# A change to a kernel

A Trainium2 kernel in raw Bass. Each change is traced through the code before it is run; then its result is given, and at the end why.

## The inputs

The reference program's inputs, by name, type and shape:

~~~text
x: float32 [8, 512, 256]
cond_256: float32 [8, 64]
cond_64: float32 [8, 64]
mask_SxS_bk1: bool [512, 512]
L0_cond_Wq: float32 [256, 256]
L0_cond_Wk: float32 [256, 256]
L0_cond_Wv: float32 [256, 256]
L0_cond_Wo: float32 [256, 256]
L0_cond_rms_scale: float32 [256]
L0_cond_Wc: float32 [512, 64]
L0_cond_bc: float32 [512]
L1_cond_rms_w: float32 [256]
L1_cond_wg_W: float32 [256, 8]
L1_cond_wg_b: float32 [8]
L1_cond_gg_W: float32 [64, 8]
L1_cond_gg_b: float32 [8]
L1_cond_W1: float32 [8, 256, 512]
L1_cond_b1: float32 [8, 512]
L1_cond_W2: float32 [8, 512, 512]
L1_cond_b2: float32 [8, 512]
L1_cond_W3: float32 [8, 512, 256]
L1_cond_b3: float32 [8, 256]
L2_cond_input_basis: float32 [64, 256]
L2_cond_mode_to_rank: float32 [64, 64]
L2_cond_output_basis: float32 [64, 256]
L3_cond_q_right: float32 [4, 64]
L3_cond_spectral_gate: float32 [1, 1, 1, 64]
~~~

## The kernel

This version passes the check below. Parts that the changes do not touch are left out, as marked.

~~~python
import numpy as np
from contextlib import ExitStack
import concourse.bass as bass
import concourse.mybir as mybir
F32 = mybir.dt.float32
F32R = mybir.dt.float32r
BF16 = mybir.dt.bfloat16
U8 = mybir.dt.uint8
I32 = mybir.dt.int32
U32 = mybir.dt.uint32
ALU = mybir.AluOpType
ACT = mybir.ActivationFunctionType
AX = mybir.AxisListType
P = 128
B, S, E = 8, 512, 256
H = 16
D = E // H
C = 64
NX = 8
M = 512
KT = E // P
ST = S // P
NT = B * ST
GH = 4
NG = H // GH
GROUPS = B * NG
# ... lines 27 to 31 left out
TW = 256
TT = TW // P
TOPK = 2
NTILES = B * S * TOPK // TW + NX - 1
# ... lines 36 to 38 left out
RW = E + 2
KB = 64
# ... lines 41 to 49 stand in the diff
        for event in events:
            n += step
            self.value[event] = n
    def at(self, event):
        return self.sem, self.value[event]
class Count:
    def __init__(self, sem, stages):
        self.sem, self.value, self.n, total = sem, {}, 0, 0
        for stage, steps in stages:
            total += steps
            self.value[stage] = total
    def at(self, stage, before=0):
        return self.sem, self.value[stage] - before
class Queue:
    def __init__(self, engine):
        self.engine, self.seen = engine, {}
    def wait_ge(self, sem, value):
        if value > self.seen.get(sem.name, 0):
            self.seen[sem.name] = value
            self.engine.wait_ge(sem, value)
def chain(b, out):
    last = b == B - 1
    out.append(("residual", b))
    for _ in range(0 if last else 6):
        yield
    out.append(("normalised", b))
    for _ in range(0 if last else 8):
# ... lines 77 to 85 left out
    for _ in range(0 if last else 4):
# ... lines 87 to 105 left out
    for _ in range(0 if last else 4):
# ... lines 107 to 158 left out
def attention_order(out, side):
# ... lines 160 to 166 left out
    def work_off():
        step = todo.pop(0)
        if step[0] == "chain":
            chains.append(chain(step[1], out))
        else:
# ... lines 172 to 177 stand in the diff
            todo += project_steps(b + 1)
        if i == 1:
# ... lines 180 to 184 left out
        for k in range(ST):
# ... lines 186 to 196 left out
                    chains.pop(0)
            if k == 1 and 0 <= i - 3 < GROUPS:
# ... lines 199 to 204 stand in the diff
    while todo:
        work_off()
    for rest in chains:
        for n, _ in enumerate(rest):
# ... lines 209 to 266 stand in the diff
            out.append(("turn", j + 2))
    add_output(NTILES - 1, TT - 1)
# ... lines 269 to 287 left out
def _build(nc, ctx, d, out):
    V, A, G, T = nc.vector, nc.scalar, nc.gpsimd, nc.tensor
    first, second, third = [], [], []
# ... lines 291 to 306 left out
    order = first + second + third
    phase = ExitStack()
    def sb(name, shape, dt=F32):
        return phase.enter_context(nc.sbuf_tensor(name, shape, dt))
    def lasting(name, shape, dt=F32):
        return ctx.enter_context(nc.sbuf_tensor(name, shape, dt))
# ... lines 313 to 329 stand in the diff
    xw = [sb(f"xw{i}", [P, ST, RW]) for i in range(TOPK)]
    x1T = sb("x1T", [P, KT, S])
    wg = sb("wg", [P, KT, NX])
    rmsw = sb("rmsw", [P, KT])
# ... lines 334 to 341 stand in the diff
    logits = sb("logits", [P, ST + 1, NX])
# ... lines 343 to 346 left out
    tbi = sb("tbi", [P, NX], I32)
# ... lines 348 to 353 stand in the diff
    mneg = sb("mneg", [P, 2, ST, S], BF16)
    most = sb("most", [P, ST, S], BF16)
    xT = [sb(f"xT{i}", [P, KT, S]) for i in range(2)]
# ... lines 357 to 364 stand in the diff
    rowmax = [sb(f"rowmax{i}", [P, GH, ST]) for i in range(2)]
# ... lines 366 to 372 stand in the diff
    osb = sb("osb", [P, ST, E])
# ... lines 374 to 377 left out
    wc = sb("wc", [C + 1, 2 * E])
# ... lines 379 to 410 stand in the diff
    def signal(name, events, step=1):
        return Signal(sem(name), events, step)
    def of(name):
        return stages(order, name)
# ... lines 415 to 429 left out
    multiplied = [signal(f"multiplied{n}", of(f"layer{n}")) for n in (1, 2, 3)]
# ... lines 431 to 439 left out
    x1T_ready = signal("x1T_ready", of("turn_x1"))
    logits_ready = signal("logits_ready", of("gate"))
    gate_exped = signal("gate_exped", of("gate_exp"))
    ranks_ready = signal("ranks_ready", of("place"))
# ... lines 444 to 451 stand in the diff
    x2T_high = signal("x2T_high", of("turn_x2"))
# ... lines 453 to 457 left out
    normal = Count(sem("normal"), [(at, 3 + at[0] % 2) for at in of("normalise")])
    squares = Count(sem("squares"), [(s, 4 if s[0] == "residual" else 1) for s in order if s[0] in ("residual", "square_x1")])
    scaled = Count(sem("scaled"), [(at, ST) for at in of("normalised")])
    PICKS = {"gate_max": 1, "gate_norm": 2, "pick": 2, "picked": 2, "index": 1}
    gate_dve = Count(sem("gate_dve"), [(s, PICKS[s[0]]) for s in order if s[0] in PICKS])
# ... lines 463 to 465 left out
    MATRIX = {"gram": 2, "eliminate": 3, "orthogonalise": 1 + 1 + 4 * BETA + 5, "norm": 3, "root": 1 + 4 * BETA, "unit": 1,
# ... lines 467 to 475 stand in the diff
    summed = signal("summed", of("last"))
# ... lines 477 to 479 left out
    max_split = Count(sem("max_split"), [(at, 5) for at in of("split_maxima")])
# ... lines 481 to 487 stand in the diff
    dma_cond, dma_wo, dma_small, dma_pad = sem("dma_cond"), sem("dma_wo"), sem("dma_small"), sem("dma_pad")
# ... lines 489 to 492 left out
    dma_mrow = [sem(f"dma_mrow{i}") for i in range(2)]
# ... lines 494 to 509 stand in the diff
    misc_users = [s for s in first if s[0] in misc_stages]
    misc_place = {s: n for n, s in enumerate(misc_users)}
# ... lines 512 to 518 left out
    outs_place = {at: n for n, at in enumerate(of("layer3"))}
    def evicted(step):
        name, *at = step
        at = tuple(at)
# ... lines 523 to 529 stand in the diff
        return bank[6 + n % 2], n >= 2 and evicted(misc_users[n - 2])
    def turns_bank(step):
        n = turns_place[step]
        return bank[6 + n % 2], n >= 2 and evicted(turns_users[n - 2])
    def side_bank(step):
        return misc_bank(step) if step in misc_place else turns_bank(step)
    def hidden_bank(step):
        n = hidden_place[step]
# ... lines 538 to 548 stand in the diff
        return col_scored.at((b * NG + NG - 1, ST - 1, GH - 1))
    def weighed_all(gi):
        return weighed.at((gi, ST - 1))
    n_rev, n_base, n_tok, n_lost, n_tile = 0, NX, 2 * NX, 2 * NX + NT, 2 * NX + NT + 1
    rev, first_row = flts[:, n_rev:n_rev + NX], flts[:, n_base:n_base + NX]
# ... lines 554 to 566 left out
        for _ in range(BETA):
# ... lines 568 to 587 left out
    def attention_done(queue):
        queue.wait_ge(*max_found.at((LAST_GROUP, GH - 1, ST - 1)))
        queue.wait_ge(*weighed_all(LAST_GROUP))
        queue.wait_ge(*normal.at((LAST_GROUP,)))
        queue.wait_ge(*counted.at((B - 1,)))
        queue.wait_ge(*gate_pool.at(("index", B - 1, TOPK - 1)))
        queue.wait_ge(tables, N_TABLE)
        for k in range(TOPK):
            queue.wait_ge(dma_scatter[k], 16 * ST * B)
        queue.wait_ge(dma_x1, 16 * B)
# ... lines 598 to 603 stand in the diff
        def load_x(b):
            if b >= 2:
                sp.wait_ge(*v_projected.at((b - 2, ST - 1)))
            start(xT[b % 2][:, :, :], xT_dram[:, b * S:(b + 1) * S].rearrange("(k p) s -> p k s", p=P)).then_inc(dma_x[b % 2], 16)
        def load_xin(b):
            if b >= 2:
                sp.wait_ge(*rooted.at(("normalised", b - 2)))
                sp.wait_ge(*rows_second.at((b - 2,)))
# ... lines 612 to 619 left out
        for name, *at in first:
# ... lines 621 to 656 left out
            elif name == "prepare":
                sp.wait_ge(constants_made, CONSTANTS)
                start(routed[NULL_ROW:NULL_ROW + TW, :].rearrange("(t p) c -> p t c", p=P), empty[:, :, :]).then_inc(dma_pad, 16)
                start(x2_dram[B * S:, :].rearrange("(t p) c -> p t c", p=P), empty[:, :, 0:E]).then_inc(dma_pad, 16)
            elif name == "maxima_rows":
                gi, = at
                b = gi // NG
                sp.wait_ge(*max_rows.at((gi,)))
                if b >= 2:
                    sp.wait_ge(*last_col(b - 2))
# ... lines 667 to 672 stand in the diff
            elif name == "normalised":
                b, = at
                sp.wait_ge(*rooted.at(("normalised", b)))
                start(x2_dram[b * S:(b + 1) * S, :].rearrange("(j p) e -> p j e", p=P), xw[0][:, :, 0:E]).then_inc(dma_x1, 16)
                if b + 2 < B:
                    load_xin(b + 2)
        sp.wait_ge(tables, N_TABLE)
        sp.wait_ge(dma_small, 16 * N_SMALL)
# ... lines 681 to 700 stand in the diff
                if j >= NS:
                    sp.wait_ge(dma_add, 16 * TT * (j - NS + 1))
# ... lines 703 to 714 stand in the diff
                start(scratch[1][:, E:E + QD], d["gate"].unsqueeze(0).to_broadcast([P, QD])).then_inc(dma_quat, 16)
            elif name == "fetch_x2":
                b, = at
                sp.wait_ge(dma_add, 16 * TT * NTILES)
                sp.wait_ge(*matrix.at(("basis_done",)))
                if b >= NL:
                    sp.wait_ge(*summed.at((b - NL, ST - 1)))
                start(x2b[b % NL][:, :, :], x2_dram[b * S:(b + 1) * S, :].rearrange("(j p) e -> p j e", p=P)).then_inc(dma_x2[b % NL], 16)
# ... lines 723 to 728 left out
    def tensor_program(engine):
        pe = Queue(engine)
        def take(bank_and_signal):
            ps, freed = bank_and_signal
# ... lines 733 to 735 left out
        def products(ps, weights, factors):
            for k, (w, x) in enumerate(zip(weights, factors)):
                for n, (p, q) in enumerate(((0, 0), (0, 1), (1, 0))):
                    product = T.matmul(ps, w[p], x[q], start=(k == 0 and n == 0), stop=(k == len(weights) - 1 and n == 2))
            return product
# ... lines 741 to 765 left out
        for step in first:
# ... lines 767 to 883 left out
        for step in second:
            name, *at = step
            if name == "turn":
                j, = at
                ps = take(turns_bank(step))
                pe.wait_ge(dma_rows[j % NS], 16 * (j // NS + 1))
                for k in range(KT):
                    for tt in range(TT):
                        product = T.transpose(ps[:, k * TW + tt * P:k * TW + (tt + 1) * P],
                                              rows[j % NS][:, tt, k * P:(k + 1) * P], ident[:, :])
                product.then_inc(rows_turned.sem, 1)
# ... lines 895 to 925 stand in the diff
            name, *at = step
            if name == "turn_x2":
                b, k = at
                ps = take(turns_bank(step))
                pe.wait_ge(dma_x2[b % NL], 16 * (b // NL + 1))
# ... lines 931 to 941 left out
    def scalar_program(engine):
        act = Queue(engine)
        for step in first:
            name, *at = step
            if name == "project":
                b, qk, half = at
                n = project_place[b, qk, half]
                ps, _ = misc_bank(step)
# ... lines 950 to 955 left out
            elif name == "project_v":
                b, st = at
                ps, _ = misc_bank(step)
# ... lines 959 to 963 left out
            elif name == "prepare":
                act.wait_ge(dma_cond, 16 * N_COND)
                A.activation(condw[:, 1], condw[:, 0], ACT.Exp, scale=-1.0).then_inc(cond_exped.sem, 1)
            elif name == "modulation":
                b, = at
                ps, _ = misc_bank(step)
                act.wait_ge(*modulated.at((b,)))
# ... lines 971 to 976 stand in the diff
                act.wait_ge(*max_turned.at((gi,)))
                if gi >= 2:
                    act.wait_ge(dma_mrow[gi % 2], 16 * GH * (gi // 2))
                A.activation(mrow[gi % 2][:, :], ps[0:GH * PARTS, :], ACT.Copy).then_inc(max_rows.sem, 1)
# ... lines 981 to 987 left out
            elif name == "project_o":
                b, st = at
                ps, _ = misc_bank(step)
# ... lines 991 to 997 left out
            elif name == "turn_x1":
                b, k = at
                ps, _ = misc_bank(step)
# ... lines 1001 to 1004 left out
            elif name == "logits":
                b, = at
                ps, _ = misc_bank(("gate", b))
# ... lines 1008 to 1016 left out
            elif name == "ranks":
                b, = at
                ps, _ = misc_bank(("place", b))
# ... lines 1020 to 1026 left out
        for x in range(0, NX, 2):
            row = nc.scalar.value_load(table[0:1, 2 * NTILES + x:2 * NTILES + x + 1], min_val=0, max_val=NULL_ROW - TW)
            nc.scalar.dma_start(routed[bass.ds(row, TW), :].rearrange("(t p) c -> p t c", p=P), empty[:, :, :]).then_inc(pads_scalar, 16)
        attention_done(act)
        for step in second:
            name, *at = step
            if name == "turn":
# ... lines 1034 to 1061 stand in the diff
                A.activation(yout[j % 2][:, tt], yout[j % 2][:, tt], ACT.Copy,
                             scale=rows[j % NS][:, tt, E:E + 1]).then_inc(y_scaled.sem, 1)
            elif name == "mixed":
                b, = at
                ps, _ = side_bank(step)
# ... lines 1067 to 1070 left out
        for step in third:
            name, *at = step
            if name == "turn_x2":
                b, k = at
                ps, _ = turns_bank(step)
# ... lines 1076 to 1087 left out
    def vector_program(engine):
# ... lines 1089 to 1100 left out
        def side_stage(step):
# ... lines 1102 to 1105 left out
            gate, norm = scratch[1][:, E:E + QD], scratch[1][:, E + QD:E + 2 * QD]
# ... lines 1107 to 1113 left out
            if name == "gram":
                ps, _ = side_bank(step)
# ... lines 1116 to 1119 left out
            elif name == "eliminate":
                j, = at
                ps, _ = side_bank(step)
# ... lines 1123 to 1185 left out
            elif name == "combined":
                b, = at
                ps, _ = side_bank(step)
# ... lines 1189 to 1191 left out
        for step in first:
# ... lines 1193 to 1221 left out
            elif name == "modulation":
                b, = at
                ps, _ = misc_bank(step)
# ... lines 1225 to 1323 left out
        def v(op, *args, **kw):
            if table_n[0]:
                dve.wait_ge(tables, table_n[0])
            op(*args, **kw).then_inc(tables, 1)
            table_n[0] += 1
# ... lines 1329 to 1332 left out
        counts = run[(B - 1) % 2][:, ST, :]
# ... lines 1334 to 1338 left out
        for n, width in enumerate((1, 2, 4)):
            v(V.tensor_copy, tb[:, 2 + n, 0:width], tb[:, 1 + n, 0:width])
            v(V.tensor_tensor, tb[:, 2 + n, width:], tb[:, 1 + n, width:], tb[:, 1 + n, :NX - width], ALU.add)
        end, base = tb[:, 4], tb[:, 5]
        v(V.tensor_tensor, base, end, tb[:, 0], ALU.subtract)
        expert, left8, first_tile, chunk, used = (tv[:, n] for n in range(5))
# ... lines 1345 to 1350 left out
        v(V.tensor_tensor, chunk, tile_no, first_tile, ALU.subtract)
        v(V.tensor_scalar, used, expert, float(NX), float(TW), ALU.is_lt, ALU.mult)
# ... lines 1353 to 1393 stand in the diff
        for step in third:
# ... lines 1395 to 1404 left out
            elif name == "last":
                b, st = at
                ps, _ = hidden_bank(step)
# ... lines 1408 to 1412 left out
    def gpsimd_program(engine):
# ... lines 1414 to 1418 left out
        def constant(op, *args, **kw):
            if made[0]:
                pool.wait_ge(constants_made, made[0])
            op(*args, **kw).then_inc(constants_made, 1)
            made[0] += 1
        G.memset(ident[:, :], 0.0).then_inc(ident_made, 1)
        pool.wait_ge(ident_made, 1)
        G.affine_select(out=ident[:, :], in_=ident[:, :], compare_op=ALU.not_equal, fill=1.0, base=0, pattern=[[-1, P]],
                        channel_multiplier=1).then_inc(ident_made, 1)
        for step in first:
# ... lines 1429 to 1435 left out
            elif name == "constants":
# ... lines 1437 to 1440 left out
                constant(G.memset, condS[C:C + 1, :], 1.0)
                constant(G.iota, ints[:, n_rev:n_rev + NX], [[-1, NX]], base=NX, channel_multiplier=0)
# ... lines 1443 to 1449 stand in the diff
                constant(G.memset, ones[:, :], 1.0)
                constant(G.memset, run[1][:, ST, :], 0.0)
                constant(G.affine_select, out=upper[:, :], in_=ones[:, :], compare_op=ALU.is_gt, fill=0.0, base=0,
                         pattern=[[1, P]], channel_multiplier=-1)
                constant(G.memset, below[:, :], -1.0)
# ... lines 1455 to 1460 stand in the diff
                done = max_split.value[gi,] - 5
# ... lines 1462 to 1558 left out
                                     xw[k][:, st, :], None).then_inc(dma_scatter[k], 16)
# ... lines 1560 to 1578 stand in the diff
    block.sync(sync_program)
# ... lines 1580 to 1583 left out
def kernel(**inputs):
# ... lines 1585 to 1588 left out
    x = a["x"].reshape(B * S, E)
# ... lines 1590 to 1595 stand in the diff
        "WqT": a["L0_cond_Wq"].T, "WkT": a["L0_cond_Wk"].T, "WvT": a["L0_cond_Wv"].T, "WoT": a["L0_cond_Wo"].T,
# ... lines 1597 to 1604 stand in the diff
    }
# ... lines 1606 to 1612 left out
~~~

## The check

Each version is built for the chip and then run in the instruction-level simulator with its race detector on. The run must end, and the outputs must be finite and agree with the reference within bounds. A version can fail by a data race, a semaphore race, a deadlock, NaN or inf, wrong values, a read of memory that it has not written, or a refusal by the build. The simulator fills memory that was never written with NaN and refuses most reads of bytes that still belong to an earlier tile.

## Change 1, to the kernel above

~~~diff
--- before.py
+++ after.py
@@ -41,9 +41,14 @@
 BETA = 3
 HT = M // P
 CW = 512
-NR, NS, NL = 2, 5, 4
+NS, NL = 5, 4
 QD = E // 4
 W_COLS = ((0, KT * M), (KT * M, (KT + HT) * M), ((KT + HT) * M, (KT + HT) * M + HT * E))
+W_ALL = W_COLS[2][1]
+B_ALL = 2 * HT + E
+CHUNKS = NX * W_ALL // CW
+CHUNKS_IN_GROUP = 2
+FIRST_HALF = (NTILES + 1) // 2
 class Signal:
     def __init__(self, sem, events, step=1):
         self.sem, self.value, n = sem, {}, 0
@@ -172,6 +177,8 @@
             out.append(step)
     out.extend(project_steps(0) + value_steps(0))
     out.append(("constants",))
+    for c in range(CHUNKS_IN_GROUP):
+        out.append(("fetch_chunk", c))
     for i in range(GROUPS + 4):
         b = i // NG
         if (i == 2 or i % NG == 0 and i) and b + 1 < B:
@@ -199,6 +206,16 @@
                 out.append(("normalise", i - 3))
             if k == 2 and 0 <= i - 1 < GROUPS:
                 out.append(("maxima_rows", i - 1))
+            for c in range(CHUNKS_IN_GROUP):
+                n = (i - 2) * CHUNKS_IN_GROUP + c
+                if k == 0 and 0 <= n < CHUNKS:
+                    out.append(("split_chunk", n))
+                if k == 3 and 0 <= n < CHUNKS:
+                    out.append(("store_chunk", n))
+                    if n + CHUNKS_IN_GROUP < CHUNKS:
+                        out.append(("fetch_chunk", n + CHUNKS_IN_GROUP))
+            if k == 3 and i == GROUPS - NG // 2:
+                out.append(("first_weights",))
             for _ in range(2 if len(todo) > 12 else 1):
                 if todo:
                     work_off()
@@ -209,58 +226,51 @@
             if n % 2:
                 next(side)
 def expert_order(out, side):
-    def fetch_weights(layer, j):
+    def fetch(layer, j):
         if j < NTILES:
             out.append(("fetch_weights", layer, j))
     def fetch_rows(j):
         if j < NTILES:
             out.append(("fetch_rows", j))
-    def split(layer, j, c):
-        if j < NTILES:
-            out.append(("split", layer, j, c))
-            if (c + 1) * CW == W_COLS[layer][1] - W_COLS[layer][0]:
-                fetch_weights(layer, j + NR)
     def add_output(j, tt):
         if j >= 0:
             out.append(("add", j, tt))
             if tt == TT - 1:
                 fetch_rows(j + NS)
     fetch_rows(0)
-    for layer in (1, 2):
-        fetch_weights(layer, 0)
-    fetch_rows(1)
-    for layer in range(3):
-        fetch_weights(layer, 1)
-    for j in range(2, NS):
+    for j in range(2):
+        for layer in range(3):
+            fetch(layer, j)
+        out.append(("fetch_biases", j))
+        fetch_rows(j + 1)
+    for j in range(3, NS):
         fetch_rows(j)
     out.append(("quaternions",))
     out.append(("turn", 0))
-    split(0, 0, 0)
-    split(0, 0, 1)
     for m in range(HT):
         out.append(("layer1", 0, m))
-        split(1, 0, m)
-    for c in range(2):
-        split(2, 0, c)
-        split(0, 1, c)
+    fetch(0, 2)
     out.append(("turn", 1))
     for j in range(NTILES):
         for m in range(HT):
             out.append(("layer2", j, m))
-            split(1, j + 1, m)
             if m == 1:
                 next(side, None)
+        fetch(1, j + 2)
         add_output(j - 1, TT - 1)
         for m in range(HT):
             if j + 1 < NTILES:
                 out.append(("layer1", j + 1, m))
-            split(2 - m // 2 * 2, j + 1 + m // 2, m % 2)
             if m == 0:
                 next(side, None)
+        fetch(0, j + 3)
         for tt in range(TT):
             out.append(("layer3", j, tt))
             if tt == 0:
                 next(side, None)
+        fetch(2, j + 2)
+        if j + 2 < NTILES:
+            out.append(("fetch_biases", j + 2))
         for tt in range(TT - 1):
             add_output(j, tt)
         if j + 2 < NTILES:
@@ -313,17 +323,18 @@
     bank = [ctx.enter_context(nc.psum_tensor(f"bank{i}", [P, 512], F32)) for i in range(8)]
     ident = lasting("ident", [P, P])
     empty = lasting("empty", [P, TT, RW])
-    table = lasting("table", [P, 2 * NTILES + NX], I32)
+    table = lasting("table", [P, 3 * NTILES + NX], I32)
     mtrT = lasting("mtrT", [KB, KB])
     obm = lasting("obm", [KB, E])
     basis = lasting("basis", [KB, E])
-    quat = lasting("quat", [P, KT, E])
     cond_cols = lasting("cond_cols", [C, 2, B])
     below = lasting("below", [KB, KB])
     elim = lasting("elim", [KB, 2 * KB])
     raw = lasting("raw", [KB, 2, KB])
     pivot = lasting("pivot", [KB, 8])
-    stacks0 = [lasting(f"{n}0", [P, H, S], BF16) for n in ("qst", "kst")]
+    with nc.sbuf_tensor("stacks0", [P, 2, H, S], BF16) as stacks0:
+        pass
+    w0 = lasting("w0", [P, 2, W_ALL], F32R)
     identb = sb("identb", [P, P], BF16)
     upper = sb("upper", [P, P], BF16)
     ones = sb("ones", [P, P], BF16)
@@ -334,8 +345,8 @@
     ggw = sb("ggw", [C + 2, NX])
     condR = sb("condR", [C + 2, B])
     newton = sb("newton", [P, 4, ST])
-    ints = sb("ints", [P, 2 * NX + NT + 1 + NTILES], I32)
-    flts = sb("flts", [P, 2 * NX + NT + 1 + NTILES])
+    ints = sb("ints", [P, 2 * NX + NT + 1 + 2 * FIRST_HALF], I32)
+    flts = sb("flts", [P, 2 * NX + NT + 1 + 2 * FIRST_HALF])
     gt = sb("gt", [P, 8, ST, NX])
     gs = sb("gs", [P, 8, ST])
     cnt = sb("cnt", [P, ST, NX], BF16)
@@ -348,6 +359,7 @@
     x1T_flat = x1T[:, :, :].rearrange("p k s -> p (k s)")
     tj = x1T_flat[:, 0:2 * NTILES * NX].rearrange("p (a t x) -> p a t x", a=2, x=NX)
     tv = x1T_flat[:, 2 * NTILES * NX:(2 * NX + 6) * NTILES].rearrange("p (a t) -> p a t", a=6)
+    loaded = x1T_flat[:, (2 * NX + 6) * NTILES:(2 * NX + 7) * NTILES + 2]
     wqk = sb("wqk", [P, 2, KT, E])
     wv = sb("wv", [P, KT, E])
     wo = sb("wo", [P, NG // 2, E])
@@ -357,8 +369,8 @@
     xin = [sb(f"xin{i}", [P, ST, E]) for i in range(2)]
     parts = [sb(f"parts{i}", [P, 2, PARTS, S], BF16) for i in range(2)]
     rest = [sb(f"rest{i}", [P, S]) for i in range(2)]
-    qst = [stacks0[0], sb("qst1", [P, H, S], BF16)]
-    kst = [stacks0[1], sb("kst1", [P, H, S], BF16)]
+    qst = [stacks0[:, 0], sb("qst1", [P, H, S], BF16)]
+    kst = [stacks0[:, 1], sb("kst1", [P, H, S], BF16)]
     vaug = [sb(f"vaug{i}", [P, ST, H, 32]) for i in range(2)]
     junk = [sb(f"junk{i}", [P, S], BF16) for i in range(2)]
     squared = [sb(f"squared{i}", [P, E], BF16) for i in range(2)]
@@ -366,7 +378,7 @@
     negm = [sb(f"negm{i}", [P, 2, GH, ST]) for i in range(2)]
     m3 = [sb(f"m3_{i}", [P, ST, GH, PARTS], BF16) for i in range(2)]
     mrow = [sb(f"mrow{i}", [GH * PARTS, S], BF16) for i in range(2)]
-    pt = [sb(f"pt{i}", [P, S]) for i in range(11)]
+    pt = [sb(f"pt{i}", [P, S]) for i in range(8)]
     turned = [sb(f"turned{i}", [P, 16, 32]) for i in range(2)]
     rden = [sb(f"rden{i}", [P, 16]) for i in range(2)]
     oT = [sb(f"oT{i}", [P, NG // 2, S]) for i in range(2)]
@@ -379,32 +391,30 @@
     rmsb = sb("rmsb", [P, E])
     gain = [sb(f"gain{i}", [P, E]) for i in range(2)]
     shift = [sb(f"shift{i}", [P, E]) for i in range(2)]
+    w_parts = [sb(f"w_parts{i}", [P, 2, CW], F32R) for i in range(CHUNKS_IN_GROUP)]
     phase.close()
-    stacked = [a[:, :, :].rearrange("p h s -> p (h s)").bitcast(F32) for a in stacks0]
-    raw_w = [[stacked[i][:, a:b] for i in range(NR)] for a, b in W_COLS]
-    w_hi = [sb(f"w_hi{i}", [P, W_COLS[2][1]], F32R) for i in range(2)]
-    w_lo = [sb(f"w_lo{i}", [P, W_COLS[2][1]], F32R) for i in range(2)]
-    bias = [sb(f"bias{i}", [P, 2 * HT]) for i in range(NS)]
-    bias3 = [sb(f"bias3_{i}", [P, E]) for i in range(NS)]
+    w = [w0, sb("w1", [P, 2, W_ALL], F32R)]
+    biases = [sb(f"biases{i}", [P, B_ALL]) for i in range(2)]
     rows = [sb(f"rows{i}", [P, TT, RW]) for i in range(NS)]
     full = [sb(f"full{i}", [P, TW]) for i in range(4)]
-    fullT = sb("fullT", [P, KT * TW])
     rowsT = [[sb(f"rowsT{i}_{n}", [P, KT, TW], F32R) for n in range(2)] for i in range(2)]
     hid1 = [[sb(f"hid1_{i}_{n}", [P, HT, TW], F32R) for n in range(2)] for i in range(2)]
     hid2 = [[sb(f"hid2_{i}_{n}", [P, HT, TW], F32R) for n in range(2)] for i in range(2)]
     yout = [sb(f"yout{i}", [P, TT, E]) for i in range(2)]
+    quat = sb("quat", [P, KT, E])
     ab = [sb(f"ab{i}", [P, KT, E]) for i in range(B)]
     rcob = [sb(f"rcob{i}", [KB, 2, E]) for i in range(2)]
     x2b = [sb(f"x2b{i}", [P, ST, E]) for i in range(NL)]
+    x2T = [sb(f"x2T{i}", [P, KT, S]) for i in range(2)]
+    fin = [sb(f"fin{i}", [P, ST, E]) for i in range(2)]
     ctx.enter_context(phase)
     scratch = [x2b[i // 2][:, i % 2 * 2:i % 2 * 2 + 2].rearrange("p s e -> p (s e)") for i in range(2 * NL)]
-    x2T = [raw_w[1][i][:, 0:KT * S].rearrange("p (k s) -> p k s", k=KT) for i in range(NR)]
-    fin = [raw_w[1][i][:, KT * S:].rearrange("p (s e) -> p s e", s=ST) for i in range(NR)]
-    x2T_hi, x2T_lo = ([w[i][:, 0:KT * S].rearrange("p (k s) -> p k s", k=KT) for i in range(2)] for w in (w_hi, w_lo))
-    ab_hi, ab_lo = ([w[i][:, KT * S:KT * (S + E)] for i in range(2)] for w in (w_hi, w_lo))
+    x2T_hi, x2T_lo = ([w[i][:, n, 0:KT * S].rearrange("p (k s) -> p k s", k=KT) for i in range(2)] for n in range(2))
+    ab_hi, ab_lo = ([w[i][:, n, KT * S:KT * (S + E)] for i in range(2)] for n in range(2))
     x_dram, xT_dram = d["x"], d["xT"]
     split_dram = nc.dram_tensor("split_parts", (B, 2, PARTS, H // 8 * P, S), BF16, kind="Internal").ap()
     x2_dram = nc.dram_tensor("x2", (B * S + TW, E), F32, kind="Internal").ap()
+    split_weights = nc.dram_tensor("split_weights", (NX, P, 2, W_ALL), U32, kind="Internal").ap()
     routed = nc.dram_tensor("routed", (LOST_ROW + P, RW), F32, kind="Internal").ap()
     def sem(name):
         return ctx.enter_context(nc.semaphore(name))
@@ -444,8 +454,8 @@
     cond_exped = signal("cond_exped", [()])
     pads_scalar = sem("pads_scalar")
     mixed_ready = signal("mixed_ready", of("mixed"))
-    full_rows = signal("full_rows", of("turn"))
-    w_high = signal("w_high", of("split"))
+    rows_high = signal("rows_high", of("turn"))
+    w_high = signal("w_high", of("split_chunk"))
     activated = signal("activated", [(n, *at) for s, *at in order for n in (1, 2) if s == f"layer{n}"])
     y_scaled = signal("y_scaled", of("layer3"))
     x2T_whole = signal("x2T_whole", of("turn_x2"))
@@ -467,9 +477,9 @@
               "gate_quat": 1, "right": 4, "left": 2, "spread": 4, "basis_copy": 1, "basis_quat": 5, "basis_done": 1,
               "ranked": 1, "combined": 1}
     matrix = Count(sem("matrix"), [(s, MATRIX[s[0]] - (s[0] == "left" and s[2] == 0)) for s in order if s[0] in MATRIX])
-    rows_split = Count(sem("rows_split"), [(at, 2) for at in of("turn")])
-    w_low = signal("w_low", of("split"))
-    hidden_high = signal("hidden_high", [(n, *at) for s, *at in order for n in (1, 2) if s == f"layer{n}"])
+    rows_split = signal("rows_split", of("turn"))
+    rectified = signal("rectified", [(n, *at) for s, *at in order for n in (1, 2) if s == f"layer{n}"])
+    hidden_low = signal("hidden_low", [(n, *at) for s, *at in order for n in (1, 2) if s == f"layer{n}"])
     y_biased = signal("y_biased", of("layer3"))
     x2T_low = signal("x2T_low", of("turn_x2"))
     ab_low = signal("ab_low", [(b,) for b in range(B)])
@@ -481,7 +491,7 @@
     rows_second = signal("rows_second", of("normalised"))
     CHOICE = {"logits": 2, "gate_max": 1, "gate_norm": 1, "pick": 3, "picked": 2, "count": 1, "ranks": 7, "slot": 1, "index": 3}
     gate_pool = Count(sem("gate_pool"), [(s, CHOICE[s[0]] - 2 * (s[0] == "picked" and s[2] > 0)) for s in order if s[0] in CHOICE])
-    hidden_low = signal("hidden_low", [(n, *at) for s, *at in order for n in (1, 2) if s == f"layer{n}"])
+    w_low = signal("w_low", of("split_chunk"))
     ROOTED = {"residual": 2 + 1 + 4 * BETA, "normalised": 1, "root_x1": 2 + 4 * BETA}
     rooted = Count(sem("rooted"), [(s, ROOTED[s[0]]) for s in order if s[0] in ROOTED])
     dma_w, dma_wv, dma_masks = sem("dma_weights"), sem("dma_value_weights"), sem("dma_masks")
@@ -494,16 +504,19 @@
     dma_x1 = sem("dma_residual")
     dma_scatter = [sem(f"dma_scatter{i}") for i in range(TOPK)]
     pads_sync = sem("pads_sync")
-    dma_w3 = [[sem(f"dma_w{n}_{i}") for i in range(NR)] for n in range(3)]
+    dma_chunk = [sem(f"dma_chunk{i}") for i in range(CHUNKS_IN_GROUP)]
+    dma_split = [sem(f"dma_split{i}") for i in range(CHUNKS_IN_GROUP)]
+    dma_layer = [[sem(f"dma_layer{n}_{i}") for i in range(2)] for n in range(3)]
+    dma_biases = [sem(f"dma_biases{i}") for i in range(2)]
     dma_rows = [sem(f"dma_rows{i}") for i in range(NS)]
-    dma_bias = [sem(f"dma_bias{i}") for i in range(NS)]
     dma_add = sem("dma_add")
     dma_quat = sem("dma_quat")
     dma_x2 = [sem(f"dma_x2_{i}") for i in range(NL)]
     dma_out = [sem(f"dma_out{i}") for i in range(2)]
     CONSTANTS = 20
+    CHANGED = 2 * NTILES + NX
     N_SMALL, N_COND, N_WO = 12, 4, 2 * GH
-    N_TABLE = 23
+    N_TABLE = 27
     PREPARED = 1 + KT + 3
     misc_stages = ("project", "project_v", "modulation", "maxima_rows", "project_o", "turn_x1", "gate", "place", "gram",
                    "eliminate")
@@ -523,7 +536,7 @@
         if name in ("gram", "eliminate", "combined"):
             return matrix.at(step, 1 if name == "gram" else 0)
         return {"project": rests, "project_v": v_ready, "modulation": gains, "maxima_rows": max_rows, "project_o": o_ready,
-                "turn_x1": x1T_ready, "gate": logits_ready, "place": ranks_ready, "mixed": mixed_ready, "turn": full_rows,
+                "turn_x1": x1T_ready, "gate": logits_ready, "place": ranks_ready, "mixed": mixed_ready, "turn": rows_split,
                 "turn_x2": x2T_whole, "last": summed}[name].at(at)
     def misc_bank(step):
         n = misc_place[step]
@@ -538,11 +551,16 @@
         if n < 4:
             return bank[n], False
         name, *at = hidden_users[n - 4]
-        freed = summed.at(tuple(at)) if name == "last" else activated.at((int(name[-1]), *at))
+        freed = summed.at(tuple(at)) if name == "last" else hidden_low.at((int(name[-1]), *at))
         return bank[n % 4], freed
-    W_SRC = ((d["W1"], M), (d["W2"], M), (d["W3"], E))
     LAST_GROUP = GROUPS - 1
-    last_split = {(layer, j): (layer, j, (W_COLS[layer][1] - W_COLS[layer][0]) // CW - 1) for layer in range(3) for j in range(NTILES)}
+    def layer_loaded(layer, j):
+        return dma_layer[layer][j % 2], 16 * (j // 2 + 1 + (j % 2 == 0))
+    def biases_loaded(j):
+        return dma_biases[j % 2], 16 * (j // 2 + 1)
+    def weights_of(j, layer, a, b):
+        first = W_COLS[layer][0]
+        return [w[j % 2][:, n, first + a:first + b] for n in range(2)]
     def last_product(layer, j):
         return multiplied[layer].at((j, (HT, HT, TT)[layer] - 1))
     def last_col(b):
@@ -598,6 +616,8 @@
         queue.wait_ge(pads_scalar, 16 * NX // 2)
         queue.wait_ge(pads_sync, 16 * NX // 2)
         queue.wait_ge(dma_pad, 32)
+        for n in range(CHUNKS_IN_GROUP):
+            queue.wait_ge(dma_split[n], 16 * CHUNKS // CHUNKS_IN_GROUP)
     def sync_program(engine):
         sp = Queue(engine)
         start = nc.sync.dma_start
@@ -667,6 +687,24 @@
                 for hh in range(GH):
                     start(qst[b % 2][KQ:KQ + PARTS, gi % NG * GH + hh, :],
                           mrow[gi % 2][hh * PARTS:(hh + 1) * PARTS, :]).then_inc(dma_mrow[gi % 2], 16)
+            elif name == "fetch_chunk":
+                c, = at
+                if c >= CHUNKS_IN_GROUP:
+                    sp.wait_ge(dma_split[c % CHUNKS_IN_GROUP], 16 * (c // CHUNKS_IN_GROUP))
+                e, a = divmod(c * CW, W_ALL)
+                start(w_parts[c % CHUNKS_IN_GROUP][:, 1].bitcast(F32), d["W"][e, :, a:a + CW]).then_inc(dma_chunk[c % CHUNKS_IN_GROUP], 16)
+            elif name == "store_chunk":
+                c, = at
+                e, a = divmod(c * CW, W_ALL)
+                sp.wait_ge(*w_low.at((c,)))
+                start(split_weights[e, :, :, a:a + CW],
+                      w_parts[c % CHUNKS_IN_GROUP][:, :, :].bitcast(U32)).then_inc(dma_split[c % CHUNKS_IN_GROUP], 16)
+            elif name == "first_weights":
+                sp.wait_ge(*last_col(B - 2))
+                for n in range(CHUNKS_IN_GROUP):
+                    sp.wait_ge(dma_split[n], 16 * W_ALL // CW // CHUNKS_IN_GROUP)
+                for layer, (a, z) in enumerate(W_COLS):
+                    start(w[0][:, :, a:z].bitcast(U32), split_weights[0, :, :, a:z]).then_inc(dma_layer[layer][0], 16)
             elif name == "residual":
                 if at[0] == 0:
                     load_xin(1)
@@ -681,20 +719,25 @@
         for x in range(1, NX, 2):
             row = nc.sync.value_load(table[0:1, 2 * NTILES + x:2 * NTILES + x + 1], min_val=0, max_val=NULL_ROW - TW)
             start(routed[bass.ds(row, TW), :].rearrange("(t p) c -> p t c", p=P), empty[:, :, :]).then_inc(pads_sync, 16)
-        def fetch_weights(layer, j):
-            src, width = W_SRC[layer]
-            if j >= NR:
-                sp.wait_ge(*w_low.at(last_split[layer, j - NR]))
-            else:
-                sp.wait_ge(*last_col(B - 2))
-            expert = nc.sync.value_load(table[0:1, NTILES + j:NTILES + j + 1], min_val=0, max_val=NX - 1)
-            start(raw_w[layer][j % NR][:, :].rearrange("p (k m) -> p k m", m=width),
-                  src[bass.ds(expert, 1)].rearrange("e (k p) m -> p (e k) m", p=P)).then_inc(dma_w3[layer][j % NR], 16)
-        fetch_weights(0, 0)
         attention_done(sp)
         for name, *at in second + third:
             if name == "fetch_weights":
-                fetch_weights(*at)
+                layer, j = at
+                if j >= 2:
+                    sp.wait_ge(*last_product(layer, j - 2))
+                elif j == 0:
+                    sp.wait_ge(dma_layer[layer][0], 16)
+                a, z = W_COLS[layer]
+                expert = nc.sync.value_load(table[0:1, NTILES + j:NTILES + j + 1], min_val=0, max_val=NX - 1)
+                other = nc.sync.value_load(table[0:1, CHANGED + j:CHANGED + j + 1], min_val=0, max_val=1)
+                start(w[j % 2][:, :, a:z].bitcast(U32), split_weights[bass.ds(expert, 1), :, :, a:z].rearrange("e p n c -> p (e n) c"),
+                      cond=other).then_inc(dma_layer[layer][j % 2], 16)
+            elif name == "fetch_biases":
+                j, = at
+                if j >= 2:
+                    sp.wait_ge(*y_scaled.at((j - 2, TT - 1)))
+                expert = nc.sync.value_load(table[0:1, NTILES + j:NTILES + j + 1], min_val=0, max_val=NX - 1)
+                start(biases[j % 2][:, :], d["biases"][bass.ds(expert, 1)].rearrange("e p c -> p (e c)")).then_inc(dma_biases[j % 2], 16)
             elif name == "fetch_rows":
                 j, = at
                 n = j % NS
@@ -703,12 +746,6 @@
                     sp.wait_ge(*y_scaled.at((j - NS, TT - 1)))
                 row = nc.sync.value_load(table[0:1, j:j + 1], min_val=0, max_val=NULL_ROW)
                 start(rows[n][:, :, :], routed[bass.ds(row, TW), :].rearrange("(t p) c -> p t c", p=P)).then_inc(dma_rows[n], 16)
-                if j >= NS:
-                    sp.wait_ge(*activated.at((2, j - NS, HT - 1)))
-                    sp.wait_ge(*y_biased.at((j - NS, TT - 1)))
-                expert = nc.sync.value_load(table[0:1, NTILES + j:NTILES + j + 1], min_val=0, max_val=NX - 1)
-                start(bias[n][:, :], d["b12"][bass.ds(expert, 1)].rearrange("e p c -> p (e c)")).then_inc(dma_bias[n], 16)
-                start(bias3[n][:, :], d["b3"][bass.ds(expert, 1)].to_broadcast([P, E])).then_inc(dma_bias[n], 16)
             elif name == "quaternions":
                 start(scratch[0], d["cond"].rearrange("b c -> (b c)").unsqueeze(0).to_broadcast([P, B * C])).then_inc(dma_quat, 16)
                 start(scratch[1][:, 0:E], d["q_right"].rearrange("b c -> (b c)").unsqueeze(0).to_broadcast([P, E])).then_inc(dma_quat, 16)
@@ -895,31 +932,27 @@
             elif name == "layer1":
                 j, m = at
                 ps = take(hidden_bank(step))
-                pe.wait_ge(*w_low.at((0, j, 1)))
+                pe.wait_ge(*layer_loaded(0, j))
                 pe.wait_ge(*rows_split.at((j,)))
-                products(ps[:, 0:TW], [[x[:, k * M + m * P:k * M + (m + 1) * P] for x in (w_hi[j % 2], w_lo[j % 2])] for k in range(KT)],
+                products(ps[:, 0:TW], [weights_of(j, 0, k * M + m * P, k * M + (m + 1) * P) for k in range(KT)],
                          [[x[:, k, :] for x in rowsT[j % 2]] for k in range(KT)]).then_inc(multiplied[0].sem, 1)
             elif name == "layer2":
                 j, m = at
-                o = W_COLS[1][0]
                 ps = take(hidden_bank(step))
-                pe.wait_ge(*w_low.at((1, j, HT - 1)))
-                for k in range(HT):
-                    pe.wait_ge(*hidden_low.at((1, j, k)))
-                products(ps[:, 0:TW], [[x[:, o + k * M + m * P:o + k * M + (m + 1) * P] for x in (w_hi[j % 2], w_lo[j % 2])] for k in range(HT)],
+                pe.wait_ge(*layer_loaded(1, j))
+                pe.wait_ge(*hidden_low.at((1, j, HT - 1)))
+                products(ps[:, 0:TW], [weights_of(j, 1, k * M + m * P, k * M + (m + 1) * P) for k in range(HT)],
                          [[x[:, k, :] for x in hid1[j % 2]] for k in range(HT)]).then_inc(multiplied[1].sem, 1)
             elif name == "layer3":
                 j, tt = at
-                o = W_COLS[2][0]
                 n = outs_place[j, tt]
                 ps = bank[4 + n % 2]
                 if n >= 2:
                     pe.wait_ge(*y_biased.at((j - 1, tt)))
-                pe.wait_ge(*w_low.at((2, j, 1)))
-                for k in range(HT):
-                    pe.wait_ge(*hidden_low.at((2, j, k)))
+                pe.wait_ge(*layer_loaded(2, j))
+                pe.wait_ge(*hidden_low.at((2, j, HT - 1)))
                 products(ps[:, 0:E], [[x[:, k, tt * P:(tt + 1) * P] for x in hid2[j % 2]] for k in range(HT)],
-                         [[x[:, o + k * E:o + (k + 1) * E] for x in (w_hi[j % 2], w_lo[j % 2])] for k in range(HT)]).then_inc(multiplied[2].sem, 1)
+                         [weights_of(j, 2, k * E, (k + 1) * E) for k in range(HT)]).then_inc(multiplied[2].sem, 1)
             else:
                 side_stage(step)
         for step in third:
@@ -971,6 +1004,11 @@
                 if b >= 2:
                     act.wait_ge(*rooted.at(("residual", b - 2)))
                 A.activation(shift[b % 2][:, :], ps[:, 0:E], ACT.Copy).then_inc(shifts.sem, 1)
+            elif name == "split_chunk":
+                c, = at
+                n = c % CHUNKS_IN_GROUP
+                act.wait_ge(dma_chunk[n], 16 * (c // CHUNKS_IN_GROUP + 1))
+                A.activation(w_parts[n][:, 0], w_parts[n][:, 1].bitcast(F32), ACT.Copy).then_inc(w_high.sem, 1)
             elif name == "maxima_rows":
                 gi, = at
                 ps, _ = misc_bank(step)
@@ -1034,28 +1072,20 @@
                 j, = at
                 ps, _ = turns_bank(step)
                 act.wait_ge(*rows_turned.at((j,)))
-                if j:
-                    act.wait_ge(*rows_split.at((j - 1,)))
-                A.activation(fullT[:, :], ps[:, :], ACT.Copy).then_inc(full_rows.sem, 1)
-            elif name == "split":
-                layer, j, c = at
-                a = W_COLS[layer][0] + c * CW
-                act.wait_ge(dma_w3[layer][j % NR], 16 * (j // NR + 1))
                 if j >= 2:
-                    act.wait_ge(*last_product(layer, j - 2))
-                A.activation(w_hi[j % 2][:, a:a + CW], raw_w[layer][j % NR][:, c * CW:(c + 1) * CW], ACT.Copy).then_inc(w_high.sem, 1)
+                    act.wait_ge(*last_product(0, j - 2))
+                A.activation(rowsT[j % 2][0][:, :, :].rearrange("p k t -> p (k t)"), ps[:, :], ACT.Copy).then_inc(rows_high.sem, 1)
             elif name in ("layer1", "layer2"):
                 n = int(name[-1])
                 j, m = at
                 ps, _ = hidden_bank(step)
-                place = activated.value[n, j, m] - 1
                 act.wait_ge(*multiplied[n - 1].at((j, m)))
-                act.wait_ge(dma_bias[j % NS], 32 * (j // NS + 1))
-                if place >= len(full):
-                    act.wait_ge(hidden_low.sem, place - len(full) + 1)
+                act.wait_ge(*biases_loaded(j))
+                if j >= 2:
+                    act.wait_ge(*last_product(n, j - 2))
                 column = (n - 1) * HT + m
-                A.activation(full[place % len(full)][:, :], ps[:, 0:TW], ACT.Relu,
-                             bias=bias[j % NS][:, column:column + 1]).then_inc(activated.sem, 1)
+                A.activation((hid1, hid2)[n - 1][j % 2][0][:, m, :], ps[:, 0:TW], ACT.Relu,
+                             bias=biases[j % 2][:, column:column + 1]).then_inc(activated.sem, 1)
             elif name == "layer3":
                 j, tt = at
                 act.wait_ge(*y_biased.at((j, tt)))
@@ -1353,41 +1383,44 @@
         v(V.tensor_tensor, chunk, chunk, used, ALU.mult)
         v(V.scalar_tensor_tensor, table[:, 0:NTILES], expert, float(REGION), chunk, ALU.mult, ALU.add)
         v(V.tensor_scalar, table[:, NTILES:2 * NTILES], expert, float(NX - 1), None, ALU.min)
-        v(V.tensor_tensor, table[:, 2 * NTILES:], first_row, counts, ALU.add)
+        v(V.memset, loaded[:, 0:1], 0.0)
+        v(V.memset, loaded[:, 1:2], -1.0)
+        v(V.tensor_scalar, loaded[:, 2:], expert, float(NX - 1), None, ALU.min)
+        v(V.tensor_tensor, table[:, CHANGED:], loaded[:, 2:], loaded[:, 0:NTILES], ALU.not_equal)
+        v(V.tensor_tensor, table[:, 2 * NTILES:CHANGED], first_row, counts, ALU.add)
         assert table_n[0] == N_TABLE, table_n
         attention_done(dve)
         for step in second:
             name, *at = step
             if name == "turn":
                 j, = at
+                ps, _ = turns_bank(step)
                 hi, lo = (rowsT[j % 2][n][:, :, :].rearrange("p k t -> p (k t)") for n in range(2))
-                dve.wait_ge(*full_rows.at((j,)))
-                if j >= 2:
-                    dve.wait_ge(*last_product(0, j - 2))
-                V.tensor_copy(hi, fullT[:, :]).then_inc(rows_split.sem, 1)
-                dve.wait_ge(*rows_split.at((j,), 1))
-                V.tensor_tensor(lo, fullT[:, :], hi.bitcast(F32), ALU.subtract).then_inc(rows_split.sem, 1)
-            elif name == "split":
-                layer, j, c = at
-                a = W_COLS[layer][0] + c * CW
-                dve.wait_ge(*w_high.at((layer, j, c)))
-                V.tensor_tensor(w_lo[j % 2][:, a:a + CW], raw_w[layer][j % NR][:, c * CW:(c + 1) * CW],
-                                w_hi[j % 2][:, a:a + CW].bitcast(F32), ALU.subtract).then_inc(w_low.sem, 1)
+                dve.wait_ge(*rows_high.at((j,)))
+                V.tensor_tensor(lo, ps[:, :], hi.bitcast(F32), ALU.subtract).then_inc(rows_split.sem, 1)
             elif name in ("layer1", "layer2"):
                 n = int(name[-1])
                 j, m = at
-                h = full[(activated.value[n, j, m] - 1) % len(full)]
+                ps, _ = hidden_bank(step)
+                hi, lo = (part[:, m, :] for part in (hid1, hid2)[n - 1][j % 2])
+                column = (n - 1) * HT + m
+                place = rectified.value[n, j, m] - 1
+                h = full[place % len(full)]
+                dve.wait_ge(*multiplied[n - 1].at((j, m)))
+                dve.wait_ge(*biases_loaded(j))
+                if place >= len(full):
+                    dve.wait_ge(hidden_low.sem, place - len(full) + 1)
+                V.tensor_scalar(h[:, :], ps[:, 0:TW], biases[j % 2][:, column:column + 1], 0.0,
+                                ALU.add, ALU.max).then_inc(rectified.sem, 1)
                 dve.wait_ge(*activated.at((n, j, m)))
-                if j >= 2:
-                    dve.wait_ge(*last_product(n, j - 2))
-                V.tensor_copy((hid1, hid2)[n - 1][j % 2][0][:, m, :], h[:, :]).then_inc(hidden_high.sem, 1)
+                dve.wait_ge(*rectified.at((n, j, m)))
+                V.tensor_tensor(lo, h[:, :], hi.bitcast(F32), ALU.subtract).then_inc(hidden_low.sem, 1)
             elif name == "layer3":
                 j, tt = at
                 dve.wait_ge(*multiplied[2].at((j, tt)))
-                dve.wait_ge(dma_bias[j % NS], 32 * (j // NS + 1))
                 if j >= 2:
                     dve.wait_ge(dma_add, 16 * TT * (j - 1))
-                V.tensor_tensor(yout[j % 2][:, tt], bank[4 + outs_place[j, tt] % 2][:, 0:E], bias3[j % NS][:, :],
+                V.tensor_tensor(yout[j % 2][:, tt], bank[4 + outs_place[j, tt] % 2][:, 0:E], biases[j % 2][:, 2 * HT:],
                                 ALU.add).then_inc(y_biased.sem, 1)
             else:
                 side_stage(step)
@@ -1443,7 +1476,7 @@
                 constant(G.iota, ints[:, n_base:n_base + NX], [[REGION, NX]], base=0, channel_multiplier=0)
                 constant(G.iota, ints[:, n_tok:n_tok + NT], [[P, NT]], base=0, channel_multiplier=1)
                 constant(G.iota, ints[:, n_lost:n_lost + 1], [[1, 1]], base=LOST_ROW, channel_multiplier=1)
-                constant(G.iota, ints[:, n_tile:n_tile + NTILES], [[1, NTILES]], base=0, channel_multiplier=0)
+                constant(G.iota, ints[:, n_tile:n_tile + 2 * FIRST_HALF], [[1, FIRST_HALF], [FIRST_HALF, 2]], base=0, channel_multiplier=0)
                 constant(G.iota, empty[:, :, E + 1].bitcast(I32), [[P, TT]], base=B * S, channel_multiplier=1)
                 constant(G.memset, empty[:, :, 0:E + 1], 0.0)
                 constant(G.memset, condR[C:C + 2, :], 1.0)
@@ -1455,6 +1488,12 @@
                 constant(G.affine_select, out=below[:, :], in_=below[:, :], compare_op=ALU.is_gt, fill=0.0, base=0,
                          pattern=[[-1, KB]], channel_multiplier=1)
                 assert made[0] == CONSTANTS, made
+            elif name == "split_chunk":
+                c, = at
+                n = c % CHUNKS_IN_GROUP
+                pool.wait_ge(*w_high.at((c,)))
+                G.tensor_tensor(w_parts[n][:, 1], w_parts[n][:, 1].bitcast(F32), w_parts[n][:, 0].bitcast(F32),
+                                ALU.subtract).then_inc(w_low.sem, 1)
             elif name == "split_maxima":
                 gi, = at
                 n, dst = negm[gi % 2], m3[gi % 2]
@@ -1560,19 +1599,11 @@
         attention_done(pool)
         for step in second:
             name, *at = step
-            if name in ("layer1", "layer2"):
-                n = int(name[-1])
-                j, m = at
-                h = full[(activated.value[n, j, m] - 1) % len(full)]
-                hi, lo = (part[:, m, :] for part in (hid1, hid2)[n - 1][j % 2])
-                pool.wait_ge(*hidden_high.at((n, j, m)))
-                G.tensor_tensor(lo, h[:, :], hi.bitcast(F32), ALU.subtract).then_inc(hidden_low.sem, 1)
-            elif name == "add":
+            if name == "add":
                 j, tt = at
-                n = j * TT + tt
                 pool.wait_ge(*y_scaled.at((j, tt)))
-                if n:
-                    pool.wait_ge(dma_add, 16 * n)
+                if j:
+                    pool.wait_ge(dma_add, 16 * TT * j)
                 G.indirect_dma_start(x2_dram, bass.IndirectOffsetOnAxis(ap=rows[j % NS][:, tt, E + 1:E + 2].bitcast(U32), axis=0),
                                      yout[j % 2][:, tt], None, compute_op=ALU.add).then_inc(dma_add, 16)
     block = ctx.enter_context(nc.Block())
@@ -1590,6 +1621,8 @@
     mask = a["mask_SxS_bk1"]
     def columns(b):
         return b.reshape(NX, M // P, P).transpose(0, 2, 1)
+    def rows_of(m):
+        return m.reshape(NX, m.shape[1] // P, P, m.shape[2]).transpose(0, 2, 1, 3).reshape(NX, P, -1)
     arrays = {
         "x": x, "xT": x.T, "mask": mask, "maskT": mask.T,
         "cond": a["cond_256"], "condT": a["cond_256"].T, "cond64T": a["cond_64"].T,
@@ -1597,8 +1630,9 @@
         "rms_scale": a["L0_cond_rms_scale"], "WcT": a["L0_cond_Wc"].T, "bc": a["L0_cond_bc"],
         "rms_w": a["L1_cond_rms_w"].reshape(KT, P).T, "wg_W": a["L1_cond_wg_W"], "wg_b": a["L1_cond_wg_b"],
         "gg_W": a["L1_cond_gg_W"], "gg_b": a["L1_cond_gg_b"],
-        "W1": a["L1_cond_W1"], "W2": a["L1_cond_W2"], "W3": a["L1_cond_W3"],
-        "b12": np.concatenate([columns(a["L1_cond_b1"]), columns(a["L1_cond_b2"])], axis=2), "b3": a["L1_cond_b3"],
+        "W": np.concatenate([rows_of(a["L1_cond_W1"]), rows_of(a["L1_cond_W2"]), rows_of(a["L1_cond_W3"])], axis=2),
+        "biases": np.concatenate([columns(a["L1_cond_b1"]), columns(a["L1_cond_b2"]),
+                                  np.broadcast_to(a["L1_cond_b3"][:, None, :], (NX, P, E))], axis=2),
         "input_basis": a["L2_cond_input_basis"], "mtr": a["L2_cond_mode_to_rank"],
         "mtrT": a["L2_cond_mode_to_rank"].T, "output_basis": a["L2_cond_output_basis"],
         "q_right": a["L3_cond_q_right"], "gate": a["L3_cond_spectral_gate"].reshape(-1),
~~~

### Trace

1. Hunks in order.
- Constants: W_ALL = 1024+2048+1024 = 4096, B_ALL = 264, CHUNKS = 64, NTILES = 32+7 = 39, FIRST_HALF = 20.
- `attention_order` gains `fetch_chunk`, `split_chunk`, `store_chunk`, `first_weights`.
- `expert_order` loses `split` and gains `fetch_biases`.
- SBUF: `table` grows, `stacks0` is opened and closed at once, `w0` follows it, `pt` goes 11 to 8, `w_parts`, `w1`, `biases`, `x2T`, `fin` are new, `quat` moves to phase two.
- DRAM `split_weights`; new semaphores; N_TABLE 27.
- `evicted("turn")` becomes `rows_split`; `hidden_bank` is freed by `hidden_low`.
- Sync: chunk DMAs, weight fetch with `cond=other`.
- PE waits on `layer_loaded`.
- ACT reads the turn bank and writes the hi parts.
- DVE now reads the hidden bank itself.
- Pool splits chunks; the `add` wait is loosened; the tile iota is permuted.
- Host arrays `W`, `biases`.

2. `stacks0` and `w0`. `stacks0` is 2·16·512·2 = 32768 B and `w0` is 2·4096·4 = 32768 B, so `w0` takes the freed bytes. `qst[0]` and `kst[0]` use the closed handle, as the passing kernel's engine programs already do with `xT` and `xw` after `phase.close()`. Does `first_weights` overwrite live stacks? It waits `last_col(B - 2)`, batch 6, the last user of slot 0. Batch 7 uses `qst1`. The step is issued at i = 32 − 2 = 30, after the groups 24..27 of batch 6. All slot-0 writes, made under the name `stacks0`, precede the `w0` write, and reads of `w0` follow it. This closes.

3. Chunk pipeline. n = (i−2)·2+c covers 0..63 for i = 2..33, inside `range(36)`.
- Chunk c: the fetch waits `dma_split[c%2] ≥ 16·(c//2)`, which is the store of c−2. For c = 2 that is 16.
- ACT waits `dma_chunk ≥ 16·(c//2+1)` and writes `[:, 0]`. The store of c−2 that read it is covered through the fetch wait.
- Pool waits `w_high` and subtracts in place; the store waits `w_low`.
- `attention_done` waits 16·64//2 = 512, which is 32 stores per slot. It matches.
- Each semaphore has one DMA in flight at a time.

4. Semaphore value in `first_weights`. It waits `dma_split[n] ≥ 16·4096//512//2 = 64`, four stores per slot, expert 0. At i = 30, k = 3, stores up to n = 57 are issued. `Queue.seen` already holds 16·29 from the fetch of chunks 58 and 59, so the wait is dropped and covered by a stronger one.

5. `layer_loaded`. Slot 0 gets 16 from `first_weights`, so j = 0 needs 32, j = 2 needs 48, j = 1 needs 16, j = 38 needs 16·21. The formula `j // 2 + 1 + (j % 2 == 0)` gives 2, 3, 1, 21. This requires a skipped `cond` DMA still to increment; the Trainium skill does not say. The fetch for j waits `last_product(layer, j - 2)`, after PE has passed the earlier value.

6. Table. Five `v` calls replace one: 23+4 = 27. `loaded` has 41 columns, ending at 23·39+2 = 899 ≤ 1024. `CHANGED` = 86, and the table has 125 columns, so 39 remain. `loaded[j]` is the expert of tile j−2, with 0 for slot 0 and −1 for slot 1. The iota stores 0, 20, 1, 21, …; j = 38 maps to tile 19, so tiles 0..38 are all covered. The definition of `tile_no` is left out.

7. `pt` from 11 to 8: its users are left out.

8. Turn stage. ACT copies `ps` into hi after `rows_turned`, and after `last_product(0, j - 2)`. DVE reads `ps` after `rows_high`, so the two PSUM reads are ordered. The lo write inherits the ACT wait. The bank is freed by `rows_split`, after both readers. Sound.

9. Layer 1 and 2 evacuation. Before the change only ACT read the hidden bank; DVE copied from `full`. Now:
- ACT: `act.wait_ge(*multiplied[n - 1].at((j, m)))`, `biases_loaded(j)`, then `A.activation(..., ps[:, 0:TW], ACT.Relu, ...)`.
- DVE: `dve.wait_ge(*multiplied[n - 1].at((j, m)))`, `biases_loaded(j)`, an optional wait on `hidden_low`, then `V.tensor_scalar(h[:, :], ps[:, 0:TW], ...)`.
- `dve.wait_ge(*activated.at((n, j, m)))` stands after that `tensor_scalar`, ahead of the subtract only.

Does anything order the two reads of the bank? Take ("layer1", 0, 0), bank 0. ACT waits `multiplied[0] ≥ 1` and `dma_biases[0] ≥ 16`. DVE waits on the same two values, with place = 0. DVE's earlier waits reach ACT only up to `rows_high (0,)`, which precedes the Relu. ACT has no wait on `rectified` or `hidden_low` anywhere in this branch. For m = 1, bank 1, DVE has seen `activated (1,0,0)` but not `(1,0,1)`. The same holds for (20, 2) and for the last, layer2 (38, 3).

Both engines are released by one increment and read columns 0:256 on all 128 partitions of one bank. The Trainium skill, "PSUM — Partial Sum Buffer", states that two different engines on the same bank and quadrant at once raise a collision error, a ScalarE read against a VectorE read included, and that colliding readers mostly get wrong data. The pair is unordered on every one of the 312 hidden steps.

10. Bank release. `hidden_low` follows the DVE subtract, which waited on `activated` and `rectified`, so PE's next write follows both reads. PE's single wait on `hidden_low.at((1, j, HT - 1))` is a count on one DVE semaphore and covers k = 0..3.

11. `biases`. The refetch waits `y_scaled (j−2, 1)`. That is an ACT instruction after `y_biased (j−2, 1)`, the last DVE read, and issued after ACT's layer-2 reads. The removed `dma_bias` wait in DVE layer3 is covered by `biases_loaded(j)` in layer1 on the same queue. ACT's hid write waits `last_product(n, j - 2)`, with index n naming the consuming layer, which is the right one.

12. `add`. Both tt of tile j now fly together on `dma_add`. Pool waits 32·j, all earlier adds, before issuing tile j. DVE's wait 32·(j−1) and sync's 32·(j−NS+1) are such boundaries, and tile j's increments start only after the boundary is full. Rows within one expert tile are distinct tokens, and pad indices are B·S + t·128 + p, also distinct.

13. Space. Phase one: `w_parts` adds 8192 B, `pt` drops 6144 B, `quat` leaves 2048 B, net about zero. Phase two: `w_hi`/`w_lo` 65536 B go; `w1` 32768, `x2T` and `fin` 16384, `quat` 2048 come. It shrinks.

14. Operands. The DMAs are bitcast to one dtype on both sides, so no cast occurs on the sync queue. Pool touches SBUF only. Each DVE op has at most one PSUM input. How the builder treats F32R bytes written through a U32 view, and a GpSimd F32R output in place, the printed lines do not decide.

15. Weighing. Counts, table and aliasing close. The questions of steps 5 and 14 rest on unseen behaviour. The fault shown in print is step 9: ACT and DVE read one PSUM bank with no semaphore between them, first at ("layer1", 0, 0) and on every schedule. A detector that ignores read pairs would let it pass, but a bank conflict is the expected first failure.

Verdict before the run: it fails with a data race (chance of passing: 22 in 100).

### Result

The version failed with a data race.

~~~text
PsumBankConflict: PSUM bank conflict (core 0): DVE READ(bank0) and the earlier Activation READ(bank0) both use PSUM bank 0, partitions 0-31, and nothing orders them: the earlier instruction is Activation instruction #791 and engine DVE is only synchronized with Activation instructions through #790.
Prior Instruction I-7487 : ACT Activation wait:S[dma_biases0]>=16 out=[dt.float32r@hid1_0_0_set:[[1024, 128], [1, 256]]] in=[dt.float32@bank0_set:[[512, 128], [1, 256]], dt.float32@biases0_set:[[264, 128], [1, 1]], 1, 0] func=ActivationFunctionType.Relu  update:S[activated]++1
Current Instruction I-11243 : DVE TensorScalarPtr wait:S[dma_biases0]>=16 out=[dt.float32@full0_set:[[256, 128], [1, 256]]] in=[dt.float32@bank0_set:[[512, 128], [1, 256]], dt.float32@biases0_set:[[264, 128], [1, 1]], 0] op0=AluOpType.add reverse0=False op1=AluOpType.max reverse1=False apply_transpose=False is_tensor_scalar_addr=False is_scalar_tensor_tensor=False is_tensor_tensor_scan=False negate_second_output=False  update:S[rectified]++1
~~~

## Trying a fix

Step 9 found this fault. Activation instruction #791, I-7487, is the Relu of ("layer1", 0, 0) into `hid1_0_0`; I-11243 is DVE's `tensor_scalar` into `full0`. Both read bank0, while DVE is synchronized only through #790. Moving the `activated` wait ahead of DVE's read supplies the missing order.

~~~diff
--- before.py
+++ after.py
@@ -1408,4 +1408,5 @@
                 h = full[place % len(full)]
                 dve.wait_ge(*multiplied[n - 1].at((j, m)))
+                dve.wait_ge(*activated.at((n, j, m)))
                 dve.wait_ge(*biases_loaded(j))
                 if place >= len(full):
@@ -1413,5 +1414,4 @@
                 V.tensor_scalar(h[:, :], ps[:, 0:TW], biases[j % 2][:, column:column + 1], 0.0,
                                 ALU.add, ALU.max).then_inc(rectified.sem, 1)
-                dve.wait_ge(*activated.at((n, j, m)))
                 dve.wait_ge(*rectified.at((n, j, m)))
                 V.tensor_tensor(lo, h[:, :], hi.bitcast(F32), ALU.subtract).then_inc(hidden_low.sem, 1)
~~~

Each `tensor_scalar` now follows the Relu on the same bank, and PE still reuses it only after `hidden_low`. No count changes. The Relu waits on no result of its own DVE step, so no cycle appears. Layer 3 and the turn bank show no such pair. The run reached layer 1, so the first conditional fetch did signal. Hidden faults may remain in the paired `add` DMAs or the later conditional fetches. Chance of passing: 77 in 100.

The patched version passed the check.

The run confirms that the moved wait closes the conflict and that no hidden fault stops the simulated run; the patched version was not run on a chip. The patch cures the fault: DVE's read of the bank now starts after the Relu has completed. It gives up the overlap of the two reads and keeps every other part of the change. The paired `add` DMAs and the later conditional fetches passed within the same run, and no run tested either alone.

## Why change 1 failed

The deciding rule is that of the Trainium skill, "PSUM — Partial Sum Buffer": two engines may not access one bank and quadrant at once, reads against reads included. Before the change these lines were protected because DVE read `full`, after `activated`, and left the bank to ACT.

A chip could be affected too wherever the two reads overlap in time (not run): that page reports status 1004 and mostly wrong data for colliding readers.

The trace in hindsight. Step 9 decided it, and its reading of the order between ACT and DVE holds. The patched version keeps every other changed line, so the simulator and builder accept the closed `stacks0` handle (step 2), the `cond=other` counts (step 5), eight `pt` buffers (step 7) and the F32R views (step 14); none of this was run on a chip. Steps 6 and 7 rested on left-out lines (`tile_no`, the users of `pt`), and the bank number in step 9 rested on the unprinted `hidden_place`, which the message confirms.

To carry over. When a change lets a second engine access a PSUM bank and quadrant that another engine also accesses, check that semaphore waits, direct or through other engines, put one access after the completion of the other, whichever comes first, and two reads included. A shared wait on the matmul releases both readers together and orders nothing between them.
